# A change to a kernel

A Trainium2 kernel in raw Bass. Each change is traced through the code before it is run; then its result is given, and at the end why.

## The inputs

The reference program's inputs, by name, type and shape:

~~~text
x: float32 [16, 256, 32, 32]
L0_conv_Wp: float32 [768, 256]
L0_conv_bp: float32 [768]
L0_conv_Wo: float32 [256, 256]
L0_conv_bo: float32 [256]
L1_conv_norm_w: float32 [256]
L1_conv_norm_b: float32 [256]
L1_conv_qkv_w: float32 [768, 256]
L1_conv_proj_w: float32 [256, 256]
L1_conv_proj_b: float32 [256]
~~~

## The kernel

This version passes the check below. Parts that the changes do not touch are left out, as marked.

~~~python
import numpy as np
import concourse.bass as bass
import concourse.mybir as mybir
from contextlib import ExitStack
F32 = mybir.dt.float32
F32R = mybir.dt.float32r
ALU = mybir.AluOpType
ACT = mybir.ActivationFunctionType
AX = mybir.AxisListType
P = 128
B, C, HW = 16, 256, 32 * 32
HEADS, D = 4, 64
CC = C // P
JT = HW // P
HALF = 512
IT = HALF // P
GROUPS = 8
GSIZE = C // GROUPS
EPS = 1e-5
Q_SCALE = D ** -0.5
L1_SCALE = C ** -0.5
LEAD = 6
LAG = 2
END = B - 1
EARLY = ()
TAKE_AFTER = 1
def heads(n, *hs):
    return [("H", h, c, n) for h in hs for c in range(2)]
def first_units(n):
    return heads(n, 0, 1) + [("H", 2, 0, n)]
def rest_units(n):
    return [("H", 2, 1, n)] + heads(n, 3)
def l1_units(n):
    return [("L", 0, c, n) for c in ((1, 0) if n < END - 1 else (0, 1))]
def tiles_of(units):
    return [(u, it) for u in units for it in range(IT)]
PRO_FILL = {0: "w0", 1: "w1", 2: "K0", 3: "Q0", 4: "w2", 5: "w3", 6: "w4", 7: "w5", 9: "Va", 10: "Vb", 13: "Q1", 15: "K1"}
PRO_DO = {1: ["x0", "x1"], 2: ["k0"], 3: ["q0"], 12: ["VS"], 14: ["q1"], 16: ["k1"], 20: ["y0"], 27: ["y1"], 33: ["O0"]}
NEXT_FILL = {0: "K0", 1: "Q0", 7: "Va", 9: "Vb", 11: "K1", 17: "Q1"}
THIS_FILL = {15: "W0", 16: "W1", 24: "g0", 25: "g1", 27: "va", 30: "vb"}
THIS_DO = {10: ["O1a"], 14: ["O1b"], 16: ["s0"], 17: ["s1"], 18: ["m0", "h0", "m1", "h1"]}
END_FILL = {15: "W0", 16: "W1", 17: "G1", 19: "G2", 24: "g0", 25: "g1", 26: "va", 28: "vb"}
END_DO = {2: ["O0"], 10: ["O1a"], 14: ["O1b"], 16: ["s0"], 17: ["s1"], 19: ["m0", "h0", "m1", "h1"]}
END_GAPS = (2, 10)
LATER = {5: 7, 21: 24}
class Slot:
    def __init__(self, tile):
        self.tile, self.score, self.fill, self.early, self.stat, self.do = tile, None, None, False, None, []
def make_slots():
    lead_in = 8 + LEAD
    starts, order = [], [None] * lead_in + tiles_of(first_units(0))
    for n in range(END):
        starts.append(len(order))
        order += tiles_of(rest_units(n) + first_units(n + 1) + (l1_units(n) if n < END - 1 else []))
    end = len(order)
    order += tiles_of(rest_units(END)) + [None] * END_GAPS[0] + tiles_of(l1_units(END - 1))
    order += [None] * END_GAPS[1] + tiles_of(l1_units(END)) + [None] * LAG
    slots = [Slot(t) for t in order]
    for s in range(len(slots) - LEAD):
        slots[s].score = slots[s + LEAD].tile
    def put(start, fills, does, n):
        for s, name in fills.items():
            slots[start + s].fill = (name, n)
        for s, names in does.items():
            slots[start + s].do += [(name, n) for name in names]
    put(0, PRO_FILL, PRO_DO, 0)
    slots[11].stat = ("bo", 0)
    for s in (20, 27):
        slots[s].do = [(slots[s].do[0][0], 1)]
    for n, start in enumerate(starts):
        put(start, NEXT_FILL, {0: ["k0"], 1: ["q0"], 12: ["k1"], 15: ["VS"], 18: ["q1"]}, n + 1)
        put(start, THIS_FILL, THIS_DO, n)
        for s in EARLY:
            slots[start + s].early = True
        slots[start + 17].stat, slots[start + 18].stat = ("G1", n), ("G2", n)
        if n < END - 1:
            put(start, {}, {34: ["y0"], 37: ["y1"]}, n + 2)
            put(start, {}, {38: ["O0"]}, n + 1)
    put(end, END_FILL, END_DO, END)
    slots[end + 26].early = True
    for s, sl in enumerate(slots):
        sl.do.sort(key=lambda d: {"VS": 0, "O1a": 0, "O1b": 0}.get(d[0], 1))
    late = {start + a: start + b for start in starts for a, b in LATER.items()}
    return slots, late, {b: a for a, b in late.items()}
SLOTS, LATE, TAKEN = make_slots()
UNITS = [sl.tile[0] for sl in SLOTS if sl.tile and sl.tile[1] == 0]
NO_HI = ("W0", "W1", "G1", "G2")
HALVED = ("Q0", "Q1", "K0", "K1", "g0", "g1", "va", "vb")
def fills_in_order():
    return [sl.fill for sl in SLOTS if sl.fill]
def ring_order():
    out = []
    for sl in SLOTS:
        out += [x for x in (sl.fill, sl.score) if x]
    return out
def value_tile(s):
    return SLOTS[s - LAG].tile if s >= LAG else None
def finished(s):
    t = value_tile(s)
    return t[0] if t and t[1] == IT - 1 else None
def taken(s):
    assert s not in TAKEN or not finished(s)
    return finished(TAKEN[s]) if s in TAKEN else None if s in LATE else finished(s)
def softmax_tile(s):
    return SLOTS[s - 1].score if s else None
def norm_tiles(s, late):
    t = softmax_tile(s) if late else softmax_tile(s - 1) if s else None
    return [t] if t and t[0][0] == "L" and (t[1] == IT - 1) == late else []
def rden_unit_of(s):
    t = softmax_tile(s)
    return t[0] if t and t[0][0] == "H" and t[1] == IT - 1 else None
def jts(tile):
    return [(tile[0], 2 * tile[1]), (tile[0], 2 * tile[1] + 1)]
def over_slots(pick):
    return [x for s in range(len(SLOTS)) for x in pick(s)]
def tasks(*names):
    return [d for sl in SLOTS for d in sl.do if d[0] in names]
def some(x):
    return [x] if x else []
H_DONE = [u for u in over_slots(lambda s: some(taken(s))) if u[0] == "H"]
SOFTMAX = over_slots(lambda s: some(softmax_tile(s)))
NORMS = over_slots(lambda s: norm_tiles(s, False) + norm_tiles(s, True))
RDEN = over_slots(lambda s: some(rden_unit_of(s)))
ORDER = {
# ... lines 125 to 135 left out
    "acc_lower": H_DONE,
    "acc_done": over_slots(lambda s: some(taken(s))),
    "half_full": [f for f in fills_in_order() if f[0] in HALVED],
    "half_hi": [f for f in fills_in_order() if f[0] in HALVED],
    "hi_done": [f for f in fills_in_order() if f[0] not in NO_HI],
    "q0_moved": [(*key, i) for key in tasks("q0") for i in range(3)],
    "k_moved": [(*key, i) for key in tasks("k0", "k1") for i in range(6)],
    "q1_moved": [(*key, i) for key in tasks("q1") for i in range(3)],
    "x0_lo": tasks("x0"),
    "lo_done": fills_in_order(),
    "split_hi": tasks("x0", "x1", "y0", "y1", "VS", "O0"),
    "pool_hi": tasks("O1a", "O1b", "h0", "h1"),
    "split_lo": tasks("x1", "y0", "y1", "O0", "O1a", "O1b", "h0", "h1"),
    "v3_lo": tasks("VS"),
    "h_done": tasks("m0", "m1"),
    "mean_done": [f for f in fills_in_order() if f[0][0] == "W"],
    "shift_done": [(n, i) for n in range(B) for i in range(2)],
    "spread_done": list(range(B)),
    "stats_done": tasks("s0", "s1"),
    "stat_full": [sl.stat for sl in SLOTS if sl.stat],
    "stat_taken": [sl.stat for sl in SLOTS if sl.stat],
    "affine_done": list(range(B)),
}
PLACE = {name: {key: i + 1 for i, key in enumerate(keys)} for name, keys in ORDER.items()}
assert all(len(PLACE[name]) == len(ORDER[name]) for name in ORDER)
def at(name, key):
    return PLACE[name][key]
def ring_buffer(key):
    return (at("ring_full", key) - 1) % 2
def build_program(nc, x, Wp, bp, Wo, bo, norm_w, norm_b, qkv_w, proj_w, proj_b, out):
# ... lines 166 to 168 left out
    with ctx:
        def sb(name, shape, dt=F32):
            return ctx.enter_context(nc.sbuf_tensor(name, shape, dt))
        def sem(name):
            return ctx.enter_context(nc.semaphore(name))
# ... lines 174 to 202 left out
        vecs = sb("vecs", [P, 4, CC])
        gmean = sb("gmean", [P, P])
        ident_word = sb("ident_word", [P, P], F32R)
        negmax = sb("negmax", [P, 2 * IT])
# ... lines 207 to 229 left out
        rows = nc.dram_tensor("rden_rows", [2, HALF], F32, kind="Internal").ap()
        ring = [ctx.enter_context(nc.psum_tensor(f"ring{i}", [P, HW], F32)) for i in range(2)]
        tbank = [ctx.enter_context(nc.psum_tensor(f"tbank{i}", [P, HALF], F32)) for i in range(2)]
        acc = [ctx.enter_context(nc.psum_tensor(f"acc{i}", [P, HALF], F32)) for i in range(2)]
        S = {name: sem(name) for name in ORDER}
# ... lines 235 to 239 left out
        hi_done, lo_done, acc_lower, acc_done = S["hi_done"], S["lo_done"], S["acc_lower"], S["acc_done"]
# ... lines 241 to 243 left out
        stat_full, stat_taken = S["stat_full"], S["stat_taken"]
# ... lines 245 to 252 left out
        CHAIN = 3
        block = ctx.enter_context(nc.Block())
        def og_of(n):
            return (k_hh[:, 0:2, :], k_ll[:, 0:2, :]) if n == END else (og_hi, og_lo)
        def normed_of(n):
            return (k_hh[:, 2:4, :], k_ll[:, 2:4, :]) if n == END else (chan_hi, chan_lo)
        def v1_of(n):
            if n < END:
                return v1_hi, v1_lo
            return [v_st[:, 2 * i:2 * i + 2, :, :].rearrange("p h j d -> p (h j d)").rearrange("p (j c) -> p j c", c=C)
                    for i in range(2)]
        def resid_of(n):
            return resid_last if n == END else resid
        def buf(u, it):
            return u[2] * IT + it
        def row_of(u):
            if u[2] == 1:
                return rden_row[:, :]
            if u[1] in (1, 2) and u != ("H", 2, 0, 0):
                return q_st[:, 1, 0:HALF].bitcast(F32)
            if u == ("H", 3, 0, END):
                return q_st[:, 0, 0:HALF].bitcast(F32)
            return v1_lo[:, 0:HALF // C, :].rearrange("p a c -> p (a c)").bitcast(F32)
        def row_rows(u):
            return slice(D * (u[1] % 2), D * (u[1] % 2) + D)
        def stage_of(name):
            return o_f[:, 1, :] if name in ("x1", "h0") else x_stage[:, :]
        def attention_part(name):
            half = "ab".find(name[2:]) if name[2:] else None
            return int(name[1]), slice(0, HW) if half is None else slice(half * HALF, (half + 1) * HALF)
        def stat_wait(engine, name, n):
            if n == END:
                engine.wait_ge(lo_done, at("lo_done", (name, n)))
            else:
                engine.wait_ge(stat_taken, at("stat_taken", (name, n)))
        low, high = slice(0, D), slice(D, 2 * D)
        def sp_program(sp):
            def load_x(n, cc):
                sp.dma_start(x_stage[:, :], x_t[n, cc]).then_inc(x_loaded, 16)
            def copy(dst, src, done):
                sp.dma_start(dst, src).then_inc(done, 16)
            def load_residual(n):
                if n == END:
                    sp.wait_ge(ring_full, at("ring_full", (("H", 3, 1, n), IT - 1)))
                else:
                    sp.wait_ge(stored, (n * 4 + 1) * 16)
                for cc in range(CC):
                    sp.dma_start(resid_of(n)[:, cc, :], x_t[n, cc]).then_inc(resid_loaded, 16)
            def send_row(u):
                sp.wait_ge(rden_unit, at("rden_unit", u))
                row, cols = rows[u[2]].rearrange("(t p) -> p t", p=P), u[2] * IT
                sp.dma_start(row[:, 0:2], rden[:, cols:cols + 2], allow_slow_non_contiguous=True).then_inc(row_sent, 16)
                sp.dma_start(row[:, 2:4], rden[:, cols + 2:cols + 4], allow_slow_non_contiguous=True).then_inc(row_sent, 16)
            def spread_row(u, reuse=None):
                sp.wait_ge(row_sent, 32 * at("rden_unit", u))
                if reuse:
                    sp.wait_ge(S[reuse[0]], at(*reuse))
                part = row_rows(u)
                sp.dma_start(row_of(u)[part, :], rows[u[2]:u[2] + 1].to_broadcast([part.stop - part.start, HALF])
                             ).then_inc(row_back[u[2]], 16)
            def store(u):
                sp.wait_ge(acc_done, at("acc_done", u))
                cols, n = slice(u[2] * HALF, u[2] * HALF + HALF), u[3]
                for cc in range(CC):
                    sp.dma_start(out_t[n, cc, :, cols], resid_of(n)[:, cc, cols]).then_inc(stored, 16)
# ... lines 318 to 333 left out
            send_row(("H", 0, 0, 0))
            sp.wait_ge(q1_moved, at("q1_moved", ("q1", 0, 2)))
            load_x(1, 0)
            spread_row(("H", 0, 0, 0))
# ... lines 338 to 349 left out
            for n in range(END):
# ... lines 351 to 362 left out
                if n < END - 1:
                    sp.wait_ge(split_lo, at("split_lo", ("h1", n)))
                    load_x(n + 2, 0)
                spread_row(("H", 1, 0, n + 1))
# ... lines 367 to 384 left out
        def pe_program(pe):
            def products(dst, terms, start=True, stop=True):
                for i, (lhs, rhs) in enumerate(terms):
                    last = nc.tensor.matmul(dst, lhs, rhs, start=start and i == 0,
                                            stop=stop and i == len(terms) - 1)
                return last
            def take_ring(key):
                i = at("ring_full", key) - 1
                if i >= 2:
                    old = ORDER["ring_full"][i - 2]
                    if old in PLACE["lo_done"]:
                        pe.wait_ge(lo_done, at("lo_done", old))
                    else:
                        pe.wait_ge(exp_done, at("exp_done", old))
                return ring[i % 2]
            def scores(tile):
# ... lines 401 to 403 left out
                if layer == "H":
                    if c == 0 and it == 0 and h % 2 == 0:
                        pe.wait_ge(lo_done, at("lo_done", (f"K{h // 2}", n)))
                        pe.wait_ge(k_moved, at("k_moved", (f"k{h // 2}", n, 5)))
                        if h == 0:
                            pe.wait_ge(q0_moved, at("q0_moved", ("q0", n, 2)))
                        else:
                            pe.wait_ge(q1_moved, at("q1_moved", ("q1", n, 2)))
                    for j in range(2):
                        keys = slice(j * HALF, (j + 1) * HALF)
                        last = products(dst[:, keys], [(q_st[:, h, q], k_hh[:, h, keys]),
                                                       (q_st[:, h, q], k_ll[:, h, keys])])
                else:
                    if tile[0] == l1_units(n)[0] and it == 0:
                        pe.wait_ge(lo_done, at("lo_done", ("g1", n)))
                    (g_hi, g_lo), (a_h, a_l) = og_of(n), normed_of(n)
                    for j in range(2):
                        keys = slice(j * HALF, (j + 1) * HALF)
                        last = products(dst[:, keys], [
                            (l[:, cc, q], r[:, cc, keys]) for cc in range(CC)
                            for l, r in ((g_hi, a_h), (g_hi, a_l), (g_lo, a_h))])
                last.then_inc(ring_full, 1)
            def by_channel(dst, w_hi, w_lo, a_h, a_l, ready=None, halved=True):
                for cc in range(CC):
                    for j in range(2):
                        cols = slice(j * HALF, (j + 1) * HALF)
                        if ready:
                            ready(cc, j)
                        last = products(dst[:, cols], [
                            (l[cc], r[:, cc, cols]) for l, r in ((w_hi, a_h), (w_hi, a_l), (w_lo, a_h))],
                            start=cc == 0, stop=cc == CC - 1)
                        if halved and (cc, j) == (CC - 1, 0):
                            last.then_inc(half_full, 1)
                return last
            def by_token(dst, half, a_h, a_l, w_hi, w_lo, halved):
                for t in range(JT // 2):
                    tok = slice((half * JT // 2 + t) * P, (half * JT // 2 + t + 1) * P)
                    last = products(dst[:, t * C:(t + 1) * C], [
                        (l[:, cc, tok], r[cc]) for cc in range(CC)
                        for l, r in ((a_h, w_hi), (a_h, w_lo), (a_l, w_hi))])
                    if halved and t == JT // 4 - 1:
                        last.then_inc(half_full, 1)
                return last
            def filler(key):
# ... lines 448 to 465 left out
                elif name == "w4":
                    for m in range(CC):
                        last = products(dst[:, m * C:(m + 1) * C], [
                            (raw_l1[:, a, m * P:(m + 1) * P], raw_l1[:, 2 + a, :]) for a in range(2)])
                elif name == "w5":
                    pe.wait_ge(lo_done, at("lo_done", ("w3", 0)))
                    for m in range(CC):
                        last = products(dst[:, m * C:(m + 1) * C], [
                            (raw_l1[:, 4 + a, m * P:(m + 1) * P], pj_t[:, a, :]) for a in range(2)])
                elif name[0] in "QK":
                    t, pair = "QK".index(name[0]), int(name[1])
                    if name == "K0" and n == 0:
                        pe.wait_ge(lo_done, at("lo_done", ("w1", 0)))
                    def channels(cc, j):
                        if name == "K0" and j == 0:
                            x = (f"{'y' if n else 'x'}{cc}", n)
                            pe.wait_ge(split_hi, at("split_hi", x))
                            if x == ("x0", 0):
                                pe.wait_ge(x0_lo, 1)
                            else:
                                pe.wait_ge(split_lo, at("split_lo", x))
# ... lines 487 to 490 left out
                    last = by_token(dst, "ab".index(name[1]), chan_hi, chan_lo, [wp_hi[:, cc, 2, :] for cc in range(CC)],
                                    [wp_lo[:, cc, 2, :] for cc in range(CC)], False)
                elif name[0] == "W":
                    def attention(cc, j):
                        if (cc, j) == (0, 0):
                            pe.wait_ge(split_hi, at("split_hi", ("O0", n)))
                            pe.wait_ge(split_lo, at("split_lo", ("O0", n)))
                        elif cc == 1:
                            part = ("O1" + "ab"[j], n)
                            pe.wait_ge(pool_hi, at("pool_hi", part))
                            pe.wait_ge(split_lo, at("split_lo", part))
                    cols = slice(int(name[1]) * P, (int(name[1]) + 1) * P)
                    last = by_channel(dst, [wo_hi[:, cc, cols] for cc in range(CC)],
                                      [wo_lo[:, cc, cols] for cc in range(CC)], *og_of(n), attention, False)
                elif name == "G1":
                    pe.wait_ge(lo_done, at("lo_done", ("W1", n)))
                    last = products(dst[:, 0:CC], [(gmean[:, :], csum[:, :])])
                elif name == "G2":
                    pe.wait_ge(spread_done, at("spread_done", n))
                    last = products(dst[:, 0:CC], [(gmean[:, :], spread[:, :])])
                elif name[0] == "g":
                    def normed(cc, j):
                        if j == 0:
                            pe.wait_ge(pool_hi, at("pool_hi", (f"h{cc}", n)))
                            pe.wait_ge(split_lo, at("split_lo", (f"h{cc}", n)))
                    cols = slice(int(name[1]) * P, (int(name[1]) + 1) * P)
                    last = by_channel(dst, [a_hi[:, cc, cols] for cc in range(CC)],
                                      [a_lo[:, cc, cols] for cc in range(CC)], *normed_of(n), normed)
                else:
                    last = by_token(dst, "ab".index(name[1]), *normed_of(n), [b_hi[:, cc, :] for cc in range(CC)],
                                    [b_lo[:, cc, :] for cc in range(CC)], True)
                last.then_inc(ring_full, 1)
            def stat(key):
                name, n = key
                if name == "bo":
                    pe.wait_ge(vec_loaded, 10 * 16)
                    pe.wait_ge(lo_done, at("lo_done", ("w2", 0)))
                    for m in range(CC):
                        last = products(acc[1][:, m:m + 1], [
                            (w[:, cc, m * P:(m + 1) * P].bitcast(F32), bias0[:, 2, cc:cc + 1])
                            for cc in range(CC) for w in (wo_hi, wo_lo)])
                    last.then_inc(stat_full, 1)
                    return
                if name == "G1":
                    pe.wait_ge(lo_done, at("lo_done", ("W1", n)))
                    pe.wait_ge(acc_done, at("acc_done", ("H", 3, 1, n)))
                    moving = csum[:, :]
                else:
                    pe.wait_ge(acc_done, at("acc_done", ("H", 0, 0, n + 1)))
                    pe.wait_ge(spread_done, at("spread_done", n))
                    moving = spread[:, :]
                products(acc[1 if name == "G1" else 0][:, 0:CC], [(gmean[:, :], moving)]).then_inc(stat_full, 1)
            def transposes(tile):
                u, it = tile
                if it == 0:
                    if u[0] == "L":
                        pe.wait_ge(norm_done, at("norm_done", (u, IT - 1)))
                    else:
                        pe.wait_ge(exp_done, at("exp_done", (u, IT - 1)))
                for u, jt in jts(tile):
                    i = at("t_full", (u, jt))
                    if i > 2:
                        pe.wait_ge(tlo_done, i - 2)
                    for q in range(IT):
                        last = nc.tensor.transpose(tbank[jt % 2][:, q * P:(q + 1) * P].bitcast(F32R),
                                                   probs_word[:, buf(u, q), jt * P:(jt + 1) * P], ident_word[:, :])
                    last.then_inc(t_full, 1)
            def values(tile):
                for u, jt in jts(tile):
                    i = at("t_full", (u, jt))
                    first, final = jt == 0, jt == JT - 1
                    layer, h, c, n = u
                    if first:
                        k = UNITS.index(u)
                        if k and (layer == "L" or UNITS[k - 1][0] == "L"):
                            pe.wait_ge(acc_done, at("acc_done", UNITS[k - 1]))
                        elif k >= 2:
                            pe.wait_ge(acc_done, at("acc_done", UNITS[k - 2]))
                        if layer == "L":
                            if u == l1_units(n)[0]:
                                pe.wait_ge(lo_done, at("lo_done", ("vb", n)))
                        elif (h, c) == (0, 0):
                            pe.wait_ge(lo_done, at("lo_done", ("Vb", n)))
                        elif (h, c) == (0, 1):
                            pe.wait_ge(stat_taken, at("stat_taken", ("G1", n - 1) if n else ("bo", 0)))
                        elif (h, c) == (1, 0) and n:
                            pe.wait_ge(stat_taken, at("stat_taken", ("G2", n - 1)))
                        elif (h, c) == (3, 0):
                            pe.wait_ge(v3_lo, at("v3_lo", ("VS", n)))
                    pe.wait_ge(thi_done, i)
                    hi, lo = pt_hi[:, jt % 4, :], pt_lo[:, jt % 4, :]
                    if layer == "H":
                        v = v_st[:, h, jt, :]
                        nc.tensor.matmul(acc[c][:, :], v, hi, start=first, stop=False)
                        pe.wait_ge(tlo_done, i)
                        last = nc.tensor.matmul(acc[c][:, :], v, lo, start=False, stop=final)
                    else:
                        vh, vl = v1_of(n)
                        for m in range(CC):
                            o = slice(m * P, (m + 1) * P)
                            products(acc[m][:, :], [(vh[:, jt, o], hi), (vl[:, jt, o], hi)],
                                     start=first, stop=False)
                        pe.wait_ge(tlo_done, i)
                        for m in range(CC):
                            o = slice(m * P, (m + 1) * P)
                            last = products(acc[m][:, :], [(vh[:, jt, o], lo)], start=False, stop=final)
                    last.then_inc(pv_done, 1)
            for s, sl in enumerate(SLOTS):
                if sl.fill and sl.early:
                    filler(sl.fill)
                if value_tile(s):
                    values(value_tile(s))
                if sl.tile:
                    transposes(sl.tile)
                if sl.stat and sl.stat[0] != "G2":
                    stat(sl.stat)
                if sl.fill and not sl.early:
                    filler(sl.fill)
                if sl.score:
                    scores(sl.score)
                if sl.stat and sl.stat[0] == "G2":
                    stat(sl.stat)
        def act_program(act):
            def upper(dst, src, **kw):
                return nc.scalar.activation(dst, src, ACT.Identity, **kw)
            def exponent(tile):
                u, it = tile
                act.wait_ge(max_done, at("max_done", tile))
                if it == 0 and UNITS.index(u) >= 2:
                    act.wait_ge(t_full, at("t_full", (UNITS[UNITS.index(u) - 2], JT - 1)))
                b = buf(u, it)
                nc.scalar.activation(probs[:, b, :], ring[ring_buffer(tile)][:, :], ACT.Exp, bias=negmax[:, b:b + 1],
                                     accum_out=den[:, b:b + 1]).then_inc(exp_done, 1)
            def fill_hi(key):
# ... lines 625 to 642 left out
                elif name[0] in "QK":
                    t, pair = "QK".index(name[0]), int(name[1])
                    dst = (q_st, k_hh)[t]
                    if key == ("K0", 0):
                        act.wait_ge(vec_loaded, 10 * 16)
                        nc.scalar.activation(bias0[:, 0, :], bias0[:, 0, :], ACT.Copy,
                                             scale=Q_SCALE).then_inc(bias_scaled, 1)
                    elif key == ("Q0", 0):
                        act.wait_ge(bias_scaled, 1)
                    if n:
# ... lines 653 to 655 left out
                        elif pair == 1:
                            act.wait_ge(q1_moved, at("q1_moved", ("q1", n - 1, 2)))
                    upper(dst[:, 2 * pair, 0:HALF], src[:, 0:HALF], bias=bias0[:, t, pair:pair + 1]).then_inc(half_hi, 1)
                    act.wait_ge(ring_full, at("ring_full", key))
                    last = upper(dst[:, 2 * pair, HALF:HW], src[:, HALF:HW], bias=bias0[:, t, pair:pair + 1])
                elif name[0] == "V":
# ... lines 662 to 668 left out
                    stage = x_stage[:, 0:JT * D].rearrange("p (j d) -> p j d", d=D)
                    if name == "Va":
                        if n:
                            act.wait_ge(split_lo, at("split_lo", ("y1", n)))
# ... lines 673 to 685 left out
            def task(key):
                name, n = key
                if name[0] in "xy":
                    cc = int(name[1])
                    if name == "y0":
                        act.wait_ge(ring_full, at("ring_full", ("K1", 0) if n == 1 else (l1_units(n - 2)[1], IT - 1)))
                    act.wait_ge(x_loaded, 16 * (CC if n == 0 else 2 * n + cc + 1))
                    upper(chan_hi[:, cc, :], stage_of(name)).then_inc(split_hi, 1)
                elif name == "VS":
                    if n:
                        act.wait_ge(pv_done, at("pv_done", (("H", 3, 1, n - 1), JT - 1)))
                    act.wait_ge(hi_done, at("hi_done", ("Vb", n)))
                    upper(v_st[:, HEADS - 1, :, 0:D],
                          x_stage[:, 0:JT * D].rearrange("p (j d) -> p j d", d=D)).then_inc(split_hi, 1)
                elif name == "O0":
# ... lines 701 to 703 left out
                    upper(og_of(n)[0][:, 0, :], o_f[:, 0, :]).then_inc(split_hi, 1)
                elif name in ("s0", "s1"):
                    m = int(name[1])
                    act.wait_ge(mean_done, at("mean_done", (f"W{m}", n)))
                    if m == 1:
                        act.wait_ge(stats_done, at("stats_done", ("s0", n)))
                    nc.scalar.activation(o_f[:, 1, :], resid_of(n)[:, m, :], ACT.Square, bias=nmean[:, m:m + 1],
                                         accum_out=spread[:, m:m + 1]).then_inc(stats_done, 1)
            def take_lower(u):
                layer, h, c, n = u
                if layer == "L":
                    return
                act.wait_ge(pv_done, at("pv_done", (u, JT - 1)))
                if (h, c) == (0, 0):
                    act.wait_ge(q0_moved, at("q0_moved", ("q0", n, 2)))
                if (h, c) == (2, 0) and n:
                    act.wait_ge(split_lo, at("split_lo", ("h1", n - 1)))
                nc.scalar.activation(o_f[D * (h % 2):D * (h % 2) + D, h // 2, c * HALF:(c + 1) * HALF],
                                     acc[c][D:2 * D, :], ACT.Identity).then_inc(acc_lower, 1)
            for cc in range(CC):
                act.dma_start((x_stage[:, :], o_f[:, 1, :])[cc], x_t[0, cc]).then_inc(x_loaded, 16)
            act.wait_ge(const_made, 3)
            upper(ident_word[:, :], ident).then_inc(ident_made, 1)
            for s, sl in enumerate(SLOTS):
# ... lines 728 to 741 left out
                if not sl.early:
                    if softmax_tile(s):
                        exponent(softmax_tile(s))
                    for key in sl.do:
                        if key[0] in ("s0", "s1"):
                            task(key)
                    if sl.fill and sl.fill[0] not in NO_HI:
                        fill_hi(sl.fill)
                for key in sl.do:
                    if key[0] not in ("s0", "s1"):
                        task(key)
        def dve_program(dve):
            def lower(dst, src, hi, scale=None, bias=None):
                if scale is None and bias is None:
                    return nc.vector.tensor_tensor(dst, src, hi.bitcast(F32), ALU.subtract)
                if bias is None:
                    return nc.vector.scalar_tensor_tensor(dst, src, scale, hi.bitcast(F32), ALU.mult, ALU.subtract)
                return nc.vector.scalar_tensor_tensor(dst, src, bias, hi.bitcast(F32), ALU.add, ALU.subtract)
            def fill_lo(key):
# ... lines 761 to 780 left out
                elif name == "w5":
                    last = lower(b_lo[:, :, :], src[:, 0:2 * C].rearrange("p (t c) -> p t c", t=2), b_hi[:, :, :])
                elif name == "Q0":
                    if n:
                        dve.wait_ge(split_lo, at("split_lo", ("O0", n - 1)))
                    lower(o_f[:, 0, 0:HALF], src[:, 0:HALF], q_st[:, 0, 0:HALF], bias=bias0[:, 0, 0:1])
                    dve.wait_ge(hi_done, at("hi_done", key))
                    last = lower(o_f[:, 0, HALF:HW], src[:, HALF:HW], q_st[:, 0, HALF:HW], bias=bias0[:, 0, 0:1])
                elif name == "Q1":
                    dve.wait_ge(v3_lo, at("v3_lo", ("VS", n)))
                    lower(x_stage[:, 0:HALF], src[:, 0:HALF], q_st[:, 2, 0:HALF], bias=bias0[:, 0, 1:2])
                    dve.wait_ge(hi_done, at("hi_done", key))
                    last = lower(x_stage[:, HALF:HW], src[:, HALF:HW], q_st[:, 2, HALF:HW], bias=bias0[:, 0, 1:2])
                elif name[0] == "K":
                    pair = int(name[1])
                    if key == ("K0", 0):
                        dve.wait_ge(vec_loaded, 10 * 16)
                    lower(k_ll[:, 2 * pair, 0:HALF], src[:, 0:HALF], k_hh[:, 2 * pair, 0:HALF], bias=bias0[:, 1, pair:pair + 1])
# ... lines 799 to 802 left out
                    half = "ab".index(name[1])
                    jt = slice(half * JT // 2, (half + 1) * JT // 2)
                    view = src[:, :].rearrange("p (j h d) -> p j h d", h=HEADS, d=D)
                    first = src[:, :].rearrange("p (j h d) -> p h j d", h=HEADS, d=D)[:, 0:HEADS - 1]
                    last = lower(v_st[:, 0:HEADS - 1, jt, D:2 * D], first, v_st[:, 0:HEADS - 1, jt, 0:D])
                elif name[0] == "W":
                    m, r = int(name[1]), resid_of(n)
                    dve.wait_ge(resid_loaded, (n + 1) * CC * 16)
                    last = nc.vector.scalar_tensor_tensor(r[:, m, :], src[:, :], vecs[:, 0, m:m + 1],
                                                          r[:, m, :], ALU.add, ALU.add,
                                                          accum_out=csum[:, m:m + 1])
                    last.then_inc(lo_done, 1)
                    dve.wait_ge(lo_done, at("lo_done", key))
                    nc.vector.tensor_scalar(nmean[:, m:m + 1], csum[:, m:m + 1], -1.0 / HW, None,
                                            ALU.mult).then_inc(mean_done, 1)
                    return
                elif name == "G1":
                    last = nc.vector.tensor_scalar(ngm[:, :], src[:, 0:CC], -1.0, None, ALU.mult)
                elif name == "G2":
                    last = nc.vector.tensor_scalar(varp[:, :], src[:, 0:CC], EPS, None, ALU.add)
                elif name[0] == "g":
                    g_hi, g_lo = og_of(n)
                    lower(g_lo[:, int(name[1]), 0:HALF], src[:, 0:HALF], g_hi[:, int(name[1]), 0:HALF])
                    dve.wait_ge(hi_done, at("hi_done", key))
                    last = lower(g_lo[:, int(name[1]), HALF:HW], src[:, HALF:HW], g_hi[:, int(name[1]), HALF:HW])
                else:
                    jt, view = "ab".index(name[1]) * JT // 2, src[:, :].rearrange("p (j c) -> p j c", c=C)
                    vh, vl = v1_of(n)
                    lower(vl[:, jt:jt + 2, :], view[:, 0:2, :], vh[:, jt:jt + 2, :])
                    dve.wait_ge(hi_done, at("hi_done", key))
                    last = lower(vl[:, jt + 2:jt + 4, :], view[:, 2:4, :], vh[:, jt + 2:jt + 4, :])
                last.then_inc(lo_done, 1)
            def shift_to_group(n):
                stat_wait(dve, "G1", n)
                dve.wait_ge(mean_done, at("mean_done", ("W1", n)))
                nc.vector.tensor_tensor(shift[:, :], ngm[:, :], nmean[:, :], ALU.subtract).then_inc(shift_done, 1)
                dve.wait_ge(shift_done, at("shift_done", (n, 0)))
                nc.vector.scalar_tensor_tensor(shift[:, :], shift[:, :], float(HW), shift[:, :],
                                               ALU.mult, ALU.mult).then_inc(shift_done, 1)
            def spread_about_group(n):
                dve.wait_ge(shift_done, at("shift_done", (n, 1)))
                dve.wait_ge(stats_done, at("stats_done", ("s1", n)))
                nc.vector.tensor_tensor(spread[:, :], spread[:, :], shift[:, :], ALU.add).then_inc(spread_done, 1)
            def take_stat(key):
                name, n = key
                src = acc[0 if name == "G2" else 1]
                dve.wait_ge(stat_full, at("stat_full", key))
                if name == "bo":
                    nc.vector.tensor_tensor(vecs[:, 0, :], src[:, 0:CC], vecs[:, 0, :], ALU.add).then_inc(stat_taken, 1)
                elif name == "G1":
                    nc.vector.tensor_scalar(ngm[:, :], src[:, 0:CC], -1.0, None, ALU.mult).then_inc(stat_taken, 1)
                else:
                    nc.vector.tensor_scalar(varp[:, :], src[:, 0:CC], EPS, None, ALU.add).then_inc(stat_taken, 1)
            def task(key):
                name, n = key
                if name == "x0":
                    dve.wait_ge(split_hi, at("split_hi", key))
                    lower(chan_lo[:, 0, :], stage_of(name), chan_hi[:, 0, :]).then_inc(x0_lo, 1)
            def take_result(u):
                layer, h, c, n = u
                cols = slice(c * HALF, (c + 1) * HALF)
                if layer == "H":
                    dve.wait_ge(acc_lower, at("acc_lower", u))
                    rows_ = slice(D * (h % 2), D * (h % 2) + D)
                    o = o_f[rows_, h // 2, cols]
                    nc.vector.tensor_tensor(o, acc[c][0:D, :], o, ALU.add).then_inc(acc_done, 1)
                else:
                    dve.wait_ge(pv_done, at("pv_done", (u, JT - 1)))
                    r = resid_of(n)
                    for m in range(CC):
                        last = nc.vector.scalar_tensor_tensor(r[:, m, cols], acc[m][:, :], vecs[:, 3, m:m + 1],
                                                              r[:, m, cols], ALU.add, ALU.add)
                    last.then_inc(acc_done, 1)
            def maximum(tile):
                b = buf(*tile)
                dve.wait_ge(ring_full, at("ring_full", tile))
                nc.vector.tensor_reduce(negmax[:, b:b + 1], ring[ring_buffer(tile)][:, :], axis=AX.X, op=ALU.max,
                                        negate=True).then_inc(max_done, 1)
            def sent_before(u):
                k = max([i for i, w in enumerate(UNITS[:UNITS.index(u)]) if w[0] == "H" and w[2] == u[2]], default=-1)
                if k >= 0:
                    dve.wait_ge(row_back[u[2]], 16 * at(f"row_back{u[2]}", UNITS[k]))
            def reciprocal(tile):
                b = buf(*tile)
                dve.wait_ge(exp_done, at("exp_done", tile))
                if tile[1] == 0:
                    sent_before(tile[0])
                nc.vector.reciprocal(rden[:, b:b + 1], den[:, b:b + 1]).then_inc(rden_done, 1)
            for s, sl in enumerate(SLOTS):
                if softmax_tile(s):
                    maximum(softmax_tile(s))
                for name, n in SLOTS[s - 1].do if s else []:
                    if name == "s1":
                        spread_about_group(n)
                for tile in norm_tiles(s, False):
# ... lines 898 to 902 left out
                if urgent:
                    take_result(u)
                if sl.stat and sl.stat[0] != "G2":
                    take_stat(sl.stat)
                    if sl.stat[0] == "G1":
                        shift_to_group(sl.stat[1])
                if sl.tile:
                    for k, (v, jt) in enumerate(jts(sl.tile)):
# ... lines 911 to 919 left out
                for key in sl.do:
                    task(key)
                    if key == ("s1", END):
                        shift_to_group(END)
                for tile in norm_tiles(s, True):
                    reciprocal(tile)
                if sl.stat and sl.stat[0] == "G2":
                    take_stat(sl.stat)
                if rden_unit_of(s):
                    v = rden_unit_of(s)
# ... lines 930 to 933 left out
        def pool_program(pool):
            pool.memset(ident, 0.0).then_inc(const_made, 1)
            pool.memset(gmean[:, :], 1.0 / (GSIZE * HW)).then_inc(const_made, 1)
            pool.wait_ge(const_made, 2)
            pool.affine_select(out=ident, in_=ident, compare_op=ALU.not_equal, fill=1.0, base=0,
                               pattern=[[-1, P]], channel_multiplier=1).then_inc(const_made, 1)
            g = gmean[:, :].rearrange("p (g c) -> p g c", c=GSIZE)
            pool.affine_select(out=g, in_=g, compare_op=ALU.is_ge, fill=0.0, base=0,
                               pattern=[[-GSIZE, P // GSIZE], [0, GSIZE]], channel_multiplier=1).then_inc(const_made, 1)
# ... lines 943 to 946 left out
            def full_width():
                nonlocal halves
                if halves:
                    pool.wait_ge(*behind)
                halves = False
            for s, sl in enumerate(SLOTS):
# ... lines 953 to 958 left out
                for key in sl.do:
                    name, n = key
                    if name == "m0":
                        steps = [(rstd, varp, mhalf, ALU.pow), (ga, rstd, vecs[:, 1, :], ALU.mult),
                                 (gam, ngm, ga, ALU.mult), (gb, vecs[:, 2, :], gam, ALU.add)]
                        full_width()
                        stat_wait(pool, "G2", n)
                        for i, (dst, a, b, op) in enumerate(steps):
                            if i:
# ... lines 968 to 970 left out
                        behind = (affine_done, at("affine_done", n))
                    if name in ("k0", "k1"):
                        even, made = 2 * int(name[1]), "K" + name[1]
                        for i, (k, half, j, source) in enumerate([
# ... lines 975 to 983 left out
                            behind, halves = (k_moved, at("k_moved", (*key, i))), True
                    elif name == "q0":
                        moves = [(q_st[low, 1, :], q_st[high, 0, :].bitcast(F32), hi_done),
                                 (q_st[high, 1, :], o_f[high, 0, :], lo_done), (q_st[high, 0, :], o_f[low, 0, :], lo_done)]
                        for i, (dst, moved, made) in enumerate(moves):
                            if behind:
                                pool.wait_ge(*behind)
                            pool.wait_ge(made, at("hi_done" if i == 0 else "lo_done", ("Q0", n)))
                            pool.tensor_copy(dst, moved).then_inc(q0_moved, 1)
                            behind, halves = (q0_moved, at("q0_moved", ("q0", n, i))), True
                    elif name == "VS":
                        full_width()
                        pool.wait_ge(split_hi, at("split_hi", key))
                        pool.tensor_tensor(v_st[:, HEADS - 1, :, D:2 * D], x_stage[:, 0:JT * D].rearrange("p (j d) -> p j d", d=D),
                                           v_st[:, HEADS - 1, :, 0:D].bitcast(F32), ALU.subtract).then_inc(v3_lo, 1)
                        behind = (v3_lo, at("v3_lo", key))
                    elif name == "q1":
                        moves = [(q_st[low, 3, :], q_st[high, 2, :].bitcast(F32), hi_done),
                                 (q_st[high, 3, :], x_stage[high, :], lo_done), (q_st[high, 2, :], x_stage[low, :], lo_done)]
                        for i, (dst, moved, made) in enumerate(moves):
                            if behind:
                                pool.wait_ge(*behind)
                            pool.wait_ge(made, at("hi_done" if i == 0 else "lo_done", ("Q1", n)))
                            pool.tensor_copy(dst, moved).then_inc(q1_moved, 1)
                            behind, halves = (q1_moved, at("q1_moved", ("q1", n, i))), True
                    elif name in ("m0", "m1"):
# ... lines 1010 to 1013 left out
                        else:
                            pool.wait_ge(q1_moved, at("q1_moved", ("q1", min(n + 1, END), 2)))
                        pool.tensor_scalar(stage_of(f"h{cc}"), resid_of(n)[:, cc, :], ga[:, cc:cc + 1], gb[:, cc:cc + 1],
                                           ALU.mult, ALU.add).then_inc(h_done, 1)
                        behind = (h_done, at("h_done", key))
                    elif name[0] in "xyOh" and name != "x0":
# ... lines 1020 to 1030 left out
                        elif name[0] == "h":
                            if cc == 0 and n < END:
                                pool.wait_ge(ring_full, at("ring_full", ("Q1", n + 1)))
                            pool.wait_ge(h_done, at("h_done", (f"m{cc}", n)))
                            pool.tensor_copy(hi[:, cc, cols], src).then_inc(pool_hi, 1)
# ... lines 1036 to 1042 left out
                if u and u[0] == "H":
# ... lines 1044 to 1047 left out
                    pool.wait_ge(row_back[u[2]], 16 * at(f"row_back{u[2]}", u))
                    pool.wait_ge(acc_done, at("acc_done", u))
                    pool.tensor_tensor(o, o, row_of(u)[part, :], ALU.mult).then_inc(o_scaled, 1)
                    behind, halves = (o_scaled, at("o_scaled", u)), True
        @block.sync
        def _(sp):
            sp_program(sp)
        @block.gpsimd
        def _(pool):
            pool_program(pool)
        @block.scalar
        def _(act):
            act_program(act)
        @block.vector
        def _(dve):
            dve_program(dve)
        @block.tensor
        def _(pe):
            pe_program(pe)
_INS = ['x', 'L0_conv_Wp', 'L0_conv_bp', 'L0_conv_Wo', 'L0_conv_bo', 'L1_conv_norm_w', 'L1_conv_norm_b',
        'L1_conv_qkv_w', 'L1_conv_proj_w', 'L1_conv_proj_b']
_OUTS = [((B, C, 32, 32), 'float32')]
def kernel(**inputs):
# ... lines 1071 to 1076 left out
    for name in _INS:
        a = _np.ascontiguousarray(inputs[name])
        arrays[f"in_{name}_dram"] = a
        args.append(nc.dram_tensor(f"in_{name}_dram", a.shape, _mybir.dt.from_np(a.dtype), kind="ExternalInput").ap())
    for i, (shape, dtype) in enumerate(_OUTS):
        dt = _mybir.dt.from_np(_np.dtype(dtype))
        args.append(nc.dram_tensor(f"out_{i}_dram", shape, dt, kind="ExternalOutput").ap())
# ... lines 1084 to 1088 left out
~~~

## The check

Each version is built for the chip and then run in the instruction-level simulator with its race detector on. The run must end, and the outputs must be finite and agree with the reference within bounds. A version can fail by a data race, a semaphore race, a deadlock, NaN or inf, wrong values, a read of memory that it has not written, or a refusal by the build. The simulator fills memory that was never written with NaN and refuses most reads of bytes that still belong to an earlier tile.

## Change 1, to the kernel above

~~~diff
--- before.py
+++ after.py
@@ -36,13 +36,13 @@
     return [(u, it) for u in units for it in range(IT)]
 PRO_FILL = {0: "w0", 1: "w1", 2: "K0", 3: "Q0", 4: "w2", 5: "w3", 6: "w4", 7: "w5", 9: "Va", 10: "Vb", 13: "Q1", 15: "K1"}
 PRO_DO = {1: ["x0", "x1"], 2: ["k0"], 3: ["q0"], 12: ["VS"], 14: ["q1"], 16: ["k1"], 20: ["y0"], 27: ["y1"], 33: ["O0"]}
-NEXT_FILL = {0: "K0", 1: "Q0", 7: "Va", 9: "Vb", 11: "K1", 17: "Q1"}
-THIS_FILL = {15: "W0", 16: "W1", 24: "g0", 25: "g1", 27: "va", 30: "vb"}
-THIS_DO = {10: ["O1a"], 14: ["O1b"], 16: ["s0"], 17: ["s1"], 18: ["m0", "h0", "m1", "h1"]}
+NEXT_FILL = {0: "K0", 1: "Q0", 7: "Va", 9: "Vb", 11: "K1", 15: "Q1"}
+THIS_FILL = {16: "W0", 17: "W1", 24: "g0", 25: "g1", 27: "va", 30: "vb"}
+THIS_DO = {10: ["O1a"], 16: ["O1b"], 17: ["s0"], 18: ["s1"], 19: ["m0", "h0", "m1", "h1"]}
 END_FILL = {15: "W0", 16: "W1", 17: "G1", 19: "G2", 24: "g0", 25: "g1", 26: "va", 28: "vb"}
 END_DO = {2: ["O0"], 10: ["O1a"], 14: ["O1b"], 16: ["s0"], 17: ["s1"], 19: ["m0", "h0", "m1", "h1"]}
 END_GAPS = (2, 10)
-LATER = {5: 7, 21: 24}
+LATER = {5: 7, 13: 15, 21: 24}
 class Slot:
     def __init__(self, tile):
         self.tile, self.score, self.fill, self.early, self.stat, self.do = tile, None, None, False, None, []
@@ -68,11 +68,11 @@
     for s in (20, 27):
         slots[s].do = [(slots[s].do[0][0], 1)]
     for n, start in enumerate(starts):
-        put(start, NEXT_FILL, {0: ["k0"], 1: ["q0"], 12: ["k1"], 15: ["VS"], 18: ["q1"]}, n + 1)
+        put(start, NEXT_FILL, {0: ["k0"], 1: ["q0"], 12: ["k1"], 14: ["VS"], 16: ["q1"]}, n + 1)
         put(start, THIS_FILL, THIS_DO, n)
         for s in EARLY:
             slots[start + s].early = True
-        slots[start + 17].stat, slots[start + 18].stat = ("G1", n), ("G2", n)
+        slots[start + 18].stat, slots[start + 19].stat = ("G1", n), ("G2", n)
         if n < END - 1:
             put(start, {}, {34: ["y0"], 37: ["y1"]}, n + 2)
             put(start, {}, {38: ["O0"]}, n + 1)
@@ -533,13 +533,13 @@
                     return
                 if name == "G1":
                     pe.wait_ge(lo_done, at("lo_done", ("W1", n)))
-                    pe.wait_ge(acc_done, at("acc_done", ("H", 3, 1, n)))
+                    pe.wait_ge(acc_done, at("acc_done", ("H", 0, 0, n + 1)))
                     moving = csum[:, :]
                 else:
-                    pe.wait_ge(acc_done, at("acc_done", ("H", 0, 0, n + 1)))
+                    pe.wait_ge(stat_taken, at("stat_taken", ("G1", n)))
                     pe.wait_ge(spread_done, at("spread_done", n))
                     moving = spread[:, :]
-                products(acc[1 if name == "G1" else 0][:, 0:CC], [(gmean[:, :], moving)]).then_inc(stat_full, 1)
+                products(acc[0][:, 0:CC], [(gmean[:, :], moving)]).then_inc(stat_full, 1)
             def transposes(tile):
                 u, it = tile
                 if it == 0:
@@ -571,8 +571,8 @@
                                 pe.wait_ge(lo_done, at("lo_done", ("vb", n)))
                         elif (h, c) == (0, 0):
                             pe.wait_ge(lo_done, at("lo_done", ("Vb", n)))
-                        elif (h, c) == (0, 1):
-                            pe.wait_ge(stat_taken, at("stat_taken", ("G1", n - 1) if n else ("bo", 0)))
+                        elif (h, c, n) == (0, 1, 0):
+                            pe.wait_ge(stat_taken, at("stat_taken", ("bo", 0)))
                         elif (h, c) == (1, 0) and n:
                             pe.wait_ge(stat_taken, at("stat_taken", ("G2", n - 1)))
                         elif (h, c) == (3, 0):
@@ -845,7 +845,7 @@
                 nc.vector.tensor_tensor(spread[:, :], spread[:, :], shift[:, :], ALU.add).then_inc(spread_done, 1)
             def take_stat(key):
                 name, n = key
-                src = acc[0 if name == "G2" else 1]
+                src = acc[1 if name == "bo" else 0]
                 dve.wait_ge(stat_full, at("stat_full", key))
                 if name == "bo":
                     nc.vector.tensor_tensor(vecs[:, 0, :], src[:, 0:CC], vecs[:, 0, :], ALU.add).then_inc(stat_taken, 1)
~~~

### Trace

1. The hunks in order.
- Tables: next image's `Q1` fill moves from offset 17 to 15; `W0`/`W1` from 15/16 to 16/17; `O1b` 14 to 16; `s0`/`s1` 16/17 to 17/18; `m0..h1` 18 to 19. `LATER` gains `13: 15`. Touches ring order, `taken` and the semaphore places built from them.
- `make_slots`: `VS` 15 to 14, `q1` 18 to 16; stats G1/G2 17/18 to 18/19.
- `stat`: G1 waits `acc_done` of ("H",0,0,n+1) instead of ("H",3,1,n); G2 waits `stat_taken` of G1; both write `acc[0]`.
- `values`: the (0,1) unit waits on `stat_taken` only for n = 0.
- `take_stat`: G1 is read from `acc[0]`.

2. Slot layout by hand. The lead-in is 14 slots, then 20 tiles, so `starts[0]` = 34, the next are 74, 114, and the last (n = 14) is 594 with 32 slots. Offsets: H2c1 0-3, H3c0 4-7, H3c1 8-11, then image n+1: H0c0 12-15, H0c1 16-19, H1c0 20-23, H1c1 24-27, H2c0 28-31, and L 32-39. `value_tile` lags by 2, so H3c1 finishes at 13 and is now taken at 15; H0c0 finishes and is taken at 17; H0c1 finishes at 21 and is taken at 24. The assert in `taken` looks at offset 15, whose value tile is offset 13, it = 1, so it holds. The order in `H_DONE` stays H3c0, H3c1, H0c0. All fills and tasks land on distinct fill slots: 15 Q1, 16 W0, 17 W1.

3. Does H0c1 overwrite `acc[1]` before H3c1 is taken, now that its G1 wait is gone? The H0c1 values begin at offset 18. The first branch still runs: `elif k >= 2: pe.wait_ge(acc_done, at("acc_done", UNITS[k - 2]))`, and `UNITS[k-2]` is ("H",3,1,n). That result is taken in vector slot 15. G1 no longer touches `acc[1]`, so nothing else holds the bank. For image 0, k = 1 and the kept `bo` wait covers `acc[1]`.

4. G1 in `acc[0]`. At offset 18 the tensor queue runs values (H0c1 into `acc[1]`), transposes, then `stat`. The wait for ("H",0,0,n+1) covers the last reader: `take_result` reads `acc[c][0:D]` after `acc_lower`, which follows the scalar read of `acc[c][D:2D]`. The matmul's start flag clears the bank's written bits, which the Trainium skill's PSUM page gives as whole bank by quadrant; no group is open in `acc[0]` because H0c0 ended with `stop=final` at offset 17.

5. G2 at 19 writes the same columns. `pe.wait_ge(stat_taken, at("stat_taken", ("G1", n)))` puts the vector read of G1 first. H1c0 starts values at 22 and waits `stat_taken` for ("G2", n-1), in its own numbering the same G2. `stat_taken` runs bo=1, G1(0)=2, G2(0)=3, ..., G2(14)=31, in the order of issue. No bank overlap is left.

6. Can G1 and its reader wait on each other? Vector slot 18 does `maximum`, then `take_stat` before its low parts of slot 18. The tensor engine before G1 needs low parts up to slot 17 (transposes wait `tlo_done` i-2), W1's `lo_done` from fill slot 17, and the H0c0 take of slot 17. All precede vector slot 18. At 19, `spread_about_group` runs because `s1` is in slot 18's tasks; the scalar `s1` waits `mean_done` of W1 from vector slot 17; G2 comes last on the tensor queue and `take_stat` late in the vector slot. The chain is the old one moved by one slot.

7. Ring. The order around the change is S13, S14, Q1, S15, W0, S16, W1, S17, S18. Q1 waits exp of S13 (scalar slot 14), S15 waits exp S14, W0 waits Q1's `lo_done`, S16 waits exp S15, W1 waits W0's `lo_done`, S17 waits exp S16, S18 waits W1. Each wait names work of an earlier slot, or an exponent issued before the same slot's fill. No cycle.

8. `VS` at 14. Scalar waits `pv_done` of ("H",3,1,n) jt 7, which tensor slot 13 produces, and `hi_done` of Vb (offset 9). So `v_st` head 3 is overwritten only after its last reader. Pool's low half waits `split_hi` for it. Then Q1 at 15 writes `x_stage` after `dve.wait_ge(v3_lo, ...)`. Vector slot 15 thus waits for Pool slot 14, which needs scalar 14 and tensor 13.

9. Late take of H3c1. `O1b` is at 16, after Pool's scale that belongs with the take at 15 (the line choosing `u` in `pool_program` is left out). The Pool scale waits `acc_done` and `row_back`. Sorting at 16 gives O1b before q1. W0 at 16 waits `pool_hi` and `split_lo` of O1b, so it needs Pool slot 16, whose inputs are vector slot 15 and earlier. Would the take at 15 block against Q1's fill? The scalar side of Q1 needs tensor slot 15, which needs `tlo_done` of slot 14 at most, so either order inside the vector or scalar slot proceeds.

10. `s0` writes `o_f[:, 1, :]` as a dump. Could it cover H3c1 columns that O1b still reads? It waits `mean_done` of W0, made after the W0 matmul, which waited on both halves of O1b. Then `m0` writes `o_f[:, 1, :]` after `stat_wait` G2, which follows `spread_done` and hence `stats_done` of `s1`. Closed.

11. `x_stage` and `chan_hi`. q1 at 16 reads `x_stage` after Q1's `lo_done`; m1 at 19 waits `q1_moved` in the visible branch. h0 waits `ring_full` of Q1(n+1); the next image's fills reading `chan` are at 0, 1, 7, 9, 11, 15, so Q1 is still the last of them and this wait still covers all of them. `q_st[:, 2:4]` of image n was last read by scores at offset 5, ahead of Q1 at 15 on the tensor queue, and matmuls complete in program order by the Trainium skill's TensorE page.

12. Row buffers. H0c1's reciprocal unit is at offset 14; its row can only reuse `rden_row` after H3c1 is scaled, now Pool slot 15. That line of `sp_program` is left out. Pool slot 15 needs only H3c1's own row, sent from unit offset 6, so a wait there would not close a cycle. `spread_row(("H", 1, 0, n + 1))` follows `split_lo` h1 at Pool 19; its row is needed at 25 and by H2c0's reciprocal at 26. Its target `q_st[:, 1, 0:HALF]` was last read by H1c0 scores at 14-17, covered by `row_sent`.

13. Last trip, n = 14: ("H",0,0,15) exists in `acc_done`, offsets up to 30 fit in 32 slots, and END keeps its own G1/G2 fills through the ring. No new operand kinds or space appear.

14. Weighing: the riskiest new access is G1 writing `acc[0]` between H0c0 and H1c0; it is closed by the `acc_done` ("H",0,0,n+1) wait before it and the G1 and G2 `stat_taken` waits after it. The shifted tasks keep their named waits. The remaining doubt is in the omitted lines that place the take of H3c1. The forecast is that the version passes.

Verdict before the run: it passes the check (chance of passing: 86 in 100).

### Result

The version passed the check. It also gave the right result on a Trainium2 chip.

## Why change 1 passed

A near version deadlocked:

~~~text
DeadlockException: Deadlock detected!
simulate(): machine quiescent with 7 timeline(s) still parked — deadlock:
  Core 0: PL waits for an instruction of its own.
  Core 0: PL is stuck at I-1160 (TensorCopy, kernel.py:1029): o_scaled (Sem110) is 7 and must be >= 8. PL I-1166 (TensorTensor, kernel.py:1050) would add 1, but comes 3 instructions after this wait, on the same engine; 120 more instructions would add to it.
  Core 0: ACT is stuck at I-3636 (EventSemaphore, just before kernel.py:721): pv_done (Sem102) is 70 and must be >= 72. PE I-16827 (Matmult, kernel.py:586) would add 1, but comes 9 instructions after I-16815, where PE is stuck; 1209 more instructions would add to it.
[cut]
~~~

From that version to this one (the hunks that bear on the fault; 3 others are left out):

~~~diff
--- before.py
+++ after.py
@@ -39,5 +39,5 @@
 NEXT_FILL = {0: "K0", 1: "Q0", 7: "Va", 9: "Vb", 11: "K1", 15: "Q1"}
 THIS_FILL = {16: "W0", 17: "W1", 24: "g0", 25: "g1", 27: "va", 30: "vb"}
-THIS_DO = {10: ["O1a"], 15: ["O1b"], 17: ["s0"], 18: ["s1"], 19: ["m0", "h0", "m1", "h1"]}
+THIS_DO = {10: ["O1a"], 16: ["O1b"], 17: ["s0"], 18: ["s1"], 19: ["m0", "h0", "m1", "h1"]}
 END_FILL = {15: "W0", 16: "W1", 17: "G1", 19: "G2", 24: "g0", 25: "g1", 26: "va", 28: "vb"}
 END_DO = {2: ["O0"], 10: ["O1a"], 14: ["O1b"], 16: ["s0"], 17: ["s1"], 19: ["m0", "h0", "m1", "h1"]}
~~~

The place most easily broken is on Pool. `LATER = {5: 7, 13: 15, 21: 24}` delays taking ("H", 3, 1, n) from offset 13 to 15. The printed part of the Pool slot loop runs `for key in sl.do:` first, and only afterwards `if u and u[0] == "H":`, whose multiply ends in `.then_inc(o_scaled, 1)`. `O1b` copies those columns, so it must sit in a later slot than the take. `16: ["O1b"]` provides that; the original kernel had the take at 13 and `O1b` at 14.

The near version kept the delayed take but had `15: ["O1b"]`. Its message says that `o_scaled` is 7 and must be at least 8, and that I-1166 would add the missing one, 3 instructions later on the same engine. Image 0 has eight H units, so the eighth is ("H", 3, 1, 0). The rule comes from code order and the message: an engine cannot pass a wait that only its own later instruction meets.

ACT's `pv_done` of 70 against 72 is likely the consequence: six of ("H", 0, 0, 1)'s eight products were done, which puts PE in offset 16, likely at `W0`'s wait for `O1b`.

In `acc[0]`, G1 follows the `acc_done` wait for ("H", 0, 0, n + 1), and G2 follows G1's `stat_taken`. For n + 1, ("H", 1, 0) waits for G2's.

The trace in hindsight. The forecast was right. Step 9 decided it: `O1b` at 16 comes after the Pool scale that goes with the take at 15. That is the ordering the near version lacked, although the step did not say that the scale stands after the task loop in its slot. Two steps are wrong in a detail that the verdict does not need. Step 2's distinct slots hold for the fills only: `O1b` and `q1` share slot 16, as step 9 says. Step 12 ties the row of ("H", 0, 1) to ("H", 3, 1), but by `row_rows` the first uses partitions 0 to 63 of `rden_row` and the second 64 to 127, so the earlier user of those bytes is ("H", 2, 1). Step 9's Pool choice of `u`, and the wait before `rden_row` is reused in step 12, rested on left-out lines. The message confirms that the `O1b` copy waits on `o_scaled`, and the pass settles the doubt about where the take is placed. Steps 3 to 5 correctly close the move of G1 into `acc[0]`.

To carry over. When a result's take is delayed by some slots, check every task that reads it against the order inside a slot: if the engine runs tasks before the finishing instruction, the reader must move to a later slot.
